# A change to a kernel

A Trainium2 kernel in raw Bass. Each change is traced through the code before it is run; then its result is given, and at the end why.

## The inputs

The reference program's inputs, by name, type and shape:

~~~text
L0_attn_x: float32 [4, 1024, 128]
L0_attn_Wq: float32 [128, 128]
L0_attn_bq: float32 [128]
L0_attn_Wk: float32 [128, 128]
L0_attn_bk: float32 [128]
L0_attn_Wv: float32 [128, 128]
L0_attn_bv: float32 [128]
L0_attn_Wo: float32 [128, 128]
L0_attn_bo: float32 [128]
L0_ffn_weight: float32 [128, 128]
L0_ffn_bias: float32 [128]
L0_ffn_delta_w: float32 [128, 4]
L0_ffn_delta_act: float32 [1]
~~~

## The kernel

This version passes the check below. Parts that the changes do not touch are left out, as marked.

~~~python
import math
from contextlib import ExitStack
import concourse.bass as bass
from concourse import mybir
F32 = mybir.dt.float32
BF16 = mybir.dt.bfloat16
I32 = mybir.dt.int32
ALU = mybir.AluOpType
ACT = mybir.ActivationFunctionType
AX = mybir.AxisListType
B, L, D = 4, 1024, 128
HEADS, HD = 16, 8
SLOTS = 4
HPS = HEADS // SLOTS
HALF = L // 2
KT = L // 128
HALVES = 2 * SLOTS
TOTAL_HALVES = B * HALVES
PAIRS = 16
LEAD = PAIRS + 8
TERMS = [(0, 0), (0, 1), (0, 2), (1, 0), (1, 1), (2, 0)]
PROD_ROWS = HD * len(TERMS)
BIAS_ROWS = 3
SHIFT_ROWS = 2
BIAS_END = PROD_ROWS + BIAS_ROWS
MAX_K = 128 - SHIFT_ROWS
VW = 32
BLK = 32
NBLK = D // BLK
FP4_MAX = 6.0
TINY = 1e-30
PREP_STEPS = 26
EPS = 1e-5
EXPONENT = 0x7F800000
ROUND = 1.5 * 2.0 ** 23 * 0.5
QSCALE = 1.0 / math.sqrt(HD)
V_TAIL = ["sums_inverted", "stats1", "moments1", "normed1", "amax", "amax_kept", "power", "scale", "inverse", "factor",
          "clipped", "exponents", "rounder", "stats2", "moments2", "normed2"]
G_TAIL = ["x_biased", "attended", "residual1", "var1", "rstd1", "z", "normed1_biased", "rounded_up", "rounded",
          "quantised", "residual2", "var2", "rstd2"]
ROUNDS = B + 1
V_LAST = ["sums_inverted", "attended", "residual1", "stats1", "moments1", "normed1", "amax", "amax_kept", "power", "scale",
          "inverse", "factor", "z", "clipped", "exponents", "rounder", "rounded_up", "rounded", "quantised", "residual2",
          "stats2", "moments2", "normed2"]
G_LAST = ["var1", "rstd1", "normed1_biased", "var2", "rstd2"]
NORM2 = V_LAST.index("residual2")
V_LAST_ORDER = ([(B - 1, step) for step in V_LAST[:NORM2]] + [(B, step) for step in V_LAST[:2]]
                + [(B - 1, step) for step in V_LAST[NORM2:]] + [(B, step) for step in V_LAST[2:]])
def v_tail(r, step):
    if isinstance(r, int) and r >= B - 1:
        return (B - 1) * len(V_TAIL) + V_LAST_ORDER.index((r, step)) + 1
    return r * len(V_TAIL) + V_TAIL.index(step) + 1
def g_tail(r, step):
    if isinstance(r, int) and r >= B - 1:
        if step == "x_biased":
            return (B - 1) * len(G_TAIL) + 1
        return (B - 1) * len(G_TAIL) + 1 + (r - (B - 1)) * len(G_LAST) + G_LAST.index(step) + 1
    return r * len(G_TAIL) + G_TAIL.index(step) + 1
EXPS = 2 * PAIRS
OWN_TURNS = 2
def exp_turn(h, e):
    return h * (EXPS + OWN_TURNS) + e + (OWN_TURNS if e >= EXPS // 2 and h < HALVES - 1 else 0)
def own_turn(h, n):
    return h * (EXPS + OWN_TURNS) + EXPS // 2 + n
EXP_TURNS = {exp_turn(h, e): (h, e) for h in range(HALVES) for e in range(EXPS)}
ROW_TURNS = HALVES * EXPS + (HALVES - 1) * OWN_TURNS
assert ROW_TURNS % 3 == 0
def own_work(h, n, first, last):
    return (not last, not last, not last, not first, not last, not first and n == 0, not first, False)[h]
def occupant(turn, first, last):
    p = turn - 3
    while p >= 0 and p not in EXP_TURNS:
        h, n = divmod(p, EXPS + OWN_TURNS)
        if own_work(h, n - EXPS // 2, first, last):
            return p
        p -= 3
    return p if p >= 0 or not first else None
def ahead(h, k):
    n = h * PAIRS + k + LEAD
    return n // PAIRS, n % PAIRS
def layer(nc, x, Wq, bq, Wk, bk, Wv, bv, Wo, bo, Wf, bf_, dw, da, bias_rows, one_rows, ident_f, ident_b, out):
    q_rows = nc.dram_tensor("query_rows", (B, PROD_ROWS, HEADS, L), BF16, kind="Internal").ap()
    k_rows = nc.dram_tensor("key_rows_scratch", (B, PROD_ROWS, HEADS, L), BF16, kind="Internal").ap()
    shift_dram = nc.dram_tensor("shift_scratch", (TOTAL_HALVES, 32, 128), BF16, kind="Internal").ap()
    inverse_dram = nc.dram_tensor("inverse_sums", (B, HEADS, L), F32, kind="Internal").ap()
    heads_dram = nc.dram_tensor("head_outputs", (B, SLOTS, 128, L), F32, kind="Internal").ap()
    ctx = ExitStack()
    with ctx:
        def sb(name, shape, dt=F32):
            return ctx.enter_context(nc.sbuf_tensor(name, shape, dt))
        def sem(name):
            return ctx.enter_context(nc.semaphore(name))
# ... lines 93 to 109 left out
        numer = sb("numer", [128, L])
        denom = sb("denom", [128, L])
        x_res = sb("x_res", [128, KT, D])
        res = sb("res", [128, KT, D])
# ... lines 114 to 143 left out
        psum = ctx.enter_context(nc.psum_tensor("psum", [128, 8, 512], F32))
        head_sum = psum[:, 7, :]
        def max_slot(k):
            return psum[:, 2 * (k % 2):2 * (k % 2) + 2, :]
        def ring(turn):
            return psum[:, 4 + turn % 3, :]
        w_loaded = sem("w_loaded")
        consts_loaded = sem("consts_loaded")
        x_loaded = sem("x_loaded")
        stack_loaded = [sem(f"stack_loaded{i}") for i in range(SLOTS)]
        consts_first, consts_rest = sem("consts_first"), sem("consts_rest")
        q_saved, k_saved = sem("q_saved"), sem("k_saved")
        shift_saved = sem("shift_saved")
        shift_loaded = [sem(f"shift_loaded{i}") for i in range(2)]
        heads_saved = [sem(f"heads_saved{i}") for i in range(2)]
        numer_loaded, sums_loaded = sem("numer_loaded"), sem("sums_loaded")
        inverse_saved, inverse_loaded = sem("inverse_saved"), sem("inverse_loaded")
        x_res_loaded = sem("x_res_loaded")
        res_free = sem("res_free")
        max_ready, max_taken = sem("max_ready"), sem("max_taken")
        scores_ready, probs_ready = sem("scores_ready"), sem("probs_ready")
        pv_done, heads_copied = sem("pv_done"), sem("heads_copied")
        shift_hi, shift_lo, shift_trn = sem("shift_hi"), sem("shift_lo"), sem("shift_trn")
        v_staged = sem("v_staged")
        xT_ready, xT_copied = sem("xT_ready"), sem("xT_copied")
        q_ready, q_copied, k_ready, k_copied = sem("q_ready"), sem("q_copied"), sem("k_ready"), sem("k_copied")
        v_ready, v_copied = sem("v_ready"), sem("v_copied")
        parts_v, parts_g = sem("parts_v"), sem("parts_g")
        tail_v, tail_g = sem("tail_v"), sem("tail_g")
        o_copied, f_copied = sem("o_copied"), sem("f_copied")
        o_ready, xqT_ready, xqT_copied, f_ready = sem("o_ready"), sem("xqT_ready"), sem("xqT_copied"), sem("f_ready")
        prep_v, prep_w, prep_wf, prep_act = sem("prep_v"), sem("prep_w"), sem("prep_wf"), sem("prep_act")
        ones_set, split0 = sem("ones_set"), sem("split0")
        zeros_first, zeros_rest = sem("zeros_first"), sem("zeros_rest")
        W_LOADS, CONST_LOADS = 16 * 5, 16 * 9
        ROW_EXPS = HALVES * EXPS
        LAST_READY = B - 1
        block = ctx.enter_context(nc.Block())
        @block.sync
        def _(sp):
            def load_x(nb):
                if isinstance(nb, int) and nb == 1:
                    sp.wait_ge(xT_ready, 1)
                elif not (isinstance(nb, int) and nb == 0):
                    sp.wait_ge(scores_ready, (nb - 1) * ROW_EXPS)
                sp.dma_start(x_in[:, :, :], x[nb, :, :].rearrange("(t p) d -> p t d", p=128)).then_inc(x_loaded, 16)
            def save_parts(nb, rows, parts, done):
                for t, term in enumerate(TERMS):
                    part = term[0] if rows is q_rows else term[1]
                    sp.dma_start(rows[nb, HD * t:HD * (t + 1), :, :].rearrange("d h t -> h d t"),
                                 parts[:, part, :]).then_inc(done, 16)
            def load_stack(nb, slot):
                if not (isinstance(nb, int) and nb == 0):
                    sp.wait_ge(scores_ready, (nb - 1) * ROW_EXPS + (2 * slot + 2) * EXPS)
                sp.wait_ge(q_saved, (nb + 1) * 16 * len(TERMS))
                sp.wait_ge(k_saved, (nb + 1) * 16 * len(TERMS))
                hs = slice(HPS * slot, HPS * (slot + 1))
                sp.dma_start(q_stack[0:PROD_ROWS, slot, :, :], q_rows[nb, :, hs, :]).then_inc(stack_loaded[slot], 16)
                sp.dma_start(k_stack[0:PROD_ROWS, slot, :, :], k_rows[nb, :, hs, :]).then_inc(stack_loaded[slot], 16)
            def load_consts(slots, done):
                sp.dma_start(q_stack[PROD_ROWS:BIAS_END, slots, :, :], one_rows[:, slots, :, :]).then_inc(done, 16)
                sp.dma_start(k_stack[PROD_ROWS:BIAS_END, slots, :, :], bias_rows[:, slots, :, :]).then_inc(done, 16)
                sp.dma_start(k_stack[MAX_K:128, slots, :, :], one_rows[0:SHIFT_ROWS, slots, :, :])\
                  .then_inc(done, 16)
            def place_shift(b, h):
                H = b * HALVES + h
# ... lines 210 to 217 left out
            def save_heads(b, h):
                sp.wait_ge(heads_copied, b * HALVES + h + 1)
                sp.dma_start(heads_dram[b, h // 2, :, (h % 2) * HALF:(h % 2 + 1) * HALF], heads_sb[:, h % 2, :])\
                  .then_inc(heads_saved[h % 2], 16)
            def load_residual(r, b, tiles):
                if not (isinstance(r, int) and r == 0):
                    if isinstance(r, int):
                        sp.wait_ge(tail_g, g_tail(r - 1, "residual2"))
                    else:
                        sp.wait_ge(max_taken, (r + 1) * (HALVES * PAIRS) + LEAD)
                a, z = tiles
                sp.dma_start(x_res[:, a:z, :], x[b, a * 128:z * 128, :].rearrange("(t p) d -> p t d", p=128))\
                  .then_inc(x_res_loaded, 16)
            def load_heads(r, b, tiles):
                a, z = tiles
                whole = z - a == KT
                for p in range(2):
                    if whole or p == a * 2 // KT:
                        sp.wait_ge(heads_saved[p], 16 * SLOTS * (b + 1))
                if not isinstance(r, int):
                    sp.wait_ge(scores_ready, (r + 1) * ROW_EXPS)
                elif 0 < r < B:
                    sp.wait_ge(tail_g, g_tail(r - 1, "rounded"))
                rows = heads_dram[b, :, :, a * 128:z * 128].rearrange("s (h r) t -> (s h) r t", r=VW)
                if whole:
                    sp.dma_start(sums_sb[:, :], rows[:, HD, :].rearrange("h (c t) -> h c t", c=8))\
                      .then_inc(sums_loaded, 16)
                else:
                    sp.dma_start(denom[:, a * 128:z * 128], rows[:, HD:2 * HD, :]).then_inc(sums_loaded, 16)
                sp.dma_start(numer[:, a * 128:z * 128], rows[:, 0:HD, :]).then_inc(numer_loaded, 16)
            def spread_inverse(r, b):
                sp.wait_ge(tail_v, v_tail(r, "sums_inverted"))
                sp.dma_start(inverse_dram[b, :, :].rearrange("h (c t) -> h c t", c=8), sums_sb[:, :])\
                  .then_inc(inverse_saved, 16)
                sp.wait_ge(inverse_saved, 16 * (r + 1))
                sp.dma_start(denom[:, :], inverse_dram[b, :, :].unsqueeze(1).broadcast_to([HEADS, HD, L]))\
                  .then_inc(inverse_loaded, 16)
            def store_out(r, b, tiles):
                sp.wait_ge(tail_v, v_tail(r, "normed2"))
                a, z = tiles
                sp.dma_start(out[b, a * 128:z * 128, :].rearrange("(t p) d -> p t d", p=128), res[:, a:z, :])\
                  .then_inc(res_free, 16)
            load_x(0)
# ... lines 261 to 284 left out
            def batch_row(b, first, last):
                nb, tb = b + 1, b - 1
                for h in range(HALVES):
                    if h == 0 and not last:
                        load_x(nb)
                    if h == 0 and not first:
                        load_stack(b, SLOTS - 1)
                        load_residual(tb, tb, ALL)
                    if h > 0:
                        save_heads(b, h - 1)
                    elif not first:
                        save_heads(tb, HALVES - 1)
                        load_heads(tb, tb, ALL)
                    if h == 1 and not first:
                        spread_inverse(tb, tb)
                    if h == 3 and not last:
                        sp.wait_ge(parts_g, 4 * b + 2)
                        save_parts(nb, q_rows, q_parts, q_saved)
                    if h == 4 and not last:
                        sp.wait_ge(parts_g, 4 * b + 4)
                        save_parts(nb, k_rows, k_parts, k_saved)
                    if h == 5 and not last:
                        load_stack(nb, 0)
                        load_stack(nb, 1)
                    if h == 6 and not last:
                        load_stack(nb, 2)
                    if h == HALVES - 1 and last:
                        load_residual(B - 1, B - 1, ALL)
                        load_heads(B - 1, B - 1, HALF0)
                    if h == HALVES - 1 and not first:
                        store_out(tb, tb, ALL)
                    if h < HALVES - 1:
                        place_shift(b, h + 1)
                    elif not last:
                        place_shift(nb, 0)
            batch_row(0, True, False)
            with sp.Fori(1, B - 1) as b:
                batch_row(b, False, False)
            batch_row(B - 1, False, True)
            save_heads(B - 1, HALVES - 1)
            load_heads(B, B - 1, HALF1)
            store_out(B - 1, B - 1, HALF0)
            store_out(B, B - 1, HALF1)
            sp.wait_ge(res_free, 16 * (ROUNDS + 1))
        @block.tensor
        def _(pe):
            def max_pair(b, h, k):
                slot, head, qt = h // 2, k // 4, k % 4
                q0 = (h % 2) * HALF + qt * 128
                m = (b * HALVES + h) * PAIRS + k
                if not isinstance(m, int) or m >= 2:
                    pe.wait_ge(max_taken, m - 1)
                for n in range(2):
# ... lines 338 to 367 left out
            def exp_half(h, k, n):
                slot, qh, kt, head = h // 2, h % 2, 2 * (k // 4) + n, k % 4
                nc.tensor.matmul(ring(exp_turn(h, 2 * k + n)), k_stack[:, slot, head, kt * 128:(kt + 1) * 128],
                                 q_stack[:, slot, head, qh * HALF:(qh + 1) * HALF], start=True, stop=True)\
                    .then_inc(scores_ready, 1)
            def weigh_values(b, h, kt):
                H = b * HALVES + h
                slot = h // 2
                pe.wait_ge(probs_ready, b * ROW_EXPS + h * EXPS + 2 * (4 * (kt // 2) + 3) + kt % 2 + 1)
                if kt == 0:
                    if h % 2 == 0:
                        pe.wait_ge(v_staged, b * SLOTS + slot + 1)
                    if not (isinstance(H, int) and H == 0):
                        pe.wait_ge(heads_copied, H)
# ... lines 382 to 387 left out
            def turn_x(nb, dst, n):
                pe.wait_ge(x_loaded, 16 * (nb + 1))
                for t in range(KT // 2):
                    mm = nc.tensor.transpose(dst[:, t * 128:(t + 1) * 128], x_in[:, n * KT // 2 + t, :], idf[:, :])
                mm.then_inc(xT_ready, 1)
            def project(nb, dst, n, w, ready):
                pe.wait_ge(xT_copied, 2 * nb + 2)
                nc.tensor.matmul(dst, wT[:, w, :], xT[:, n * 512:(n + 1) * 512], start=True, stop=True)\
                    .then_inc(ready, 1)
            def project_values(nb, dst, n):
                pe.wait_ge(xT_copied, 2 * nb + 2)
                for t in range(KT // 2):
                    t0 = (n * KT // 2 + t) * 128
                    mm = nc.tensor.matmul(dst[:, t * 128:(t + 1) * 128], xT[:, t0:t0 + 128], wT[:, 2, :],
                                          start=True, stop=True)
                mm.then_inc(v_ready, 1)
            def project_out(r, dst, tiles):
                if isinstance(r, int) and r >= B - 1:
                    pe.wait_ge(tail_v, v_tail(r, "attended"))
                else:
                    pe.wait_ge(tail_g, g_tail(r, "attended"))
                for n, t in enumerate(range(*tiles)):
                    mm = nc.tensor.matmul(dst[:, n * 128:(n + 1) * 128],
                                          numer[:, t * 128:(t + 1) * 128], wT[:, 3, :], start=True, stop=True)
                mm.then_inc(o_ready, 1)
            def turn_quantised(r, dst, tiles):
                if isinstance(r, int) and r >= B - 1:
                    pe.wait_ge(tail_v, v_tail(r, "quantised"))
                else:
                    pe.wait_ge(tail_g, g_tail(r, "quantised"))
                flat_dst = dst.bitcast(BF16)
                for n, t in enumerate(range(*tiles)):
                    mm = nc.tensor.transpose(flat_dst[:, n * 128:(n + 1) * 128], xq[:, t, :], idb[:, :])
                mm.then_inc(xqT_ready, 1)
# ... lines 422 to 449 left out
            def batch_row(b, first, last):
                nb, tb = b + 1, b - 1
                for h in range(HALVES):
                    for k in range(PAIRS):
                        mh, mk = ahead(h, k)
                        if mh < HALVES or not last:
                            mb, mh = (b, mh) if mh < HALVES else (nb, mh - HALVES)
                            if mk == 0 and mh % 2 == 0:
                                pe.wait_ge(stack_loaded[mh // 2], (mb + 1) * 16 * 2)
                                if first and h == 0:
                                    pe.wait_ge(consts_rest, 16 * 3)
                            max_pair(mb, mh, mk)
                        if k == 0:
                            pe.wait_ge(shift_loaded[h % 2], 16 * (b * SLOTS + h // 2 + 1))
                            if first and h == 0:
                                pe.wait_ge(prep_v, PREP_STEPS)
                        for n in range(2):
                            wait_bank(b, exp_turn(h, 2 * k + n), first, last)
                            exp_half(h, k, n)
                        if k == 1 or k == 3:
                            if h > 0:
                                weigh_values(b, h - 1, KT - 2 + k // 2)
                            elif not first:
                                weigh_values(tb, HALVES - 1, KT - 2 + k // 2)
                        if k >= 5 and k % 2 == 1:
                            weigh_values(b, h, (k - 5) // 2)
                        if last and h == HALVES - 1 and k == 12:
                            pe.wait_ge(max_taken, TOTAL_HALVES * PAIRS)
                            project_out(B - 1, psum[:, 0, :], (0, KT // 2))
                        if k == 7:
                            for n in range(2):
                                if not own_work(h, n, first, last):
                                    continue
                                turn = own_turn(h, n)
                                dst, half = ring(turn), (n * KT // 2, (n + 1) * KT // 2)
                                wait_bank(b, turn, first, last)
                                if h == 0:
                                    turn_x(nb, dst, n)
                                if h == 1:
                                    project(nb, dst, n, 0, q_ready)
                                if h == 2:
                                    project(nb, dst, n, 1, k_ready)
                                if h == 3:
                                    project_out(tb, dst, half)
                                if h == 4:
                                    project_values(nb, dst, n)
                                if h == 5:
                                    turn_quantised(tb, dst, (0, KT))
                                if h == 6:
                                    linear(tb, dst, half)
# ... lines 500 to 513 left out
        def _(act):
            def flat(t):
                return t.rearrange("p a b -> p (a b)")
            def half(t, n):
                return t[:, n * 512:(n + 1) * 512]
            def copy_xT(nb, src, n):
                act.wait_ge(xT_ready, 2 * nb + n + 1)
                if n == 0 and not (isinstance(nb, int) and nb == 0):
                    act.wait_ge(v_ready, 2 * nb)
                nc.scalar.activation(half(xT, n), src, ACT.Identity).then_inc(xT_copied, 1)
            def copy_q(nb, src, n):
                act.wait_ge(q_ready, 2 * nb + n + 1)
                nc.scalar.activation(half(q_full, n), src, ACT.Identity, bias=bias_cols[:, 2:3], scale=QSCALE)\
                    .then_inc(q_copied, 1)
            def copy_k(nb, src, n):
                act.wait_ge(k_ready, 2 * nb + n + 1)
                nc.scalar.activation(half(k_full, n), src, ACT.Identity, bias=bias_cols[:, 1:2]).then_inc(k_copied, 1)
            def copy_v(nb, src, n):
                act.wait_ge(v_ready, 2 * nb + n + 1)
                if n == 0 and not (isinstance(nb, int) and nb == 0):
                    act.wait_ge(v_staged, nb * SLOTS)
                nc.scalar.activation(half(flat(v_full[:, :, :]), n), src, ACT.Identity).then_inc(v_copied, 1)
            def copy_xqT(r, src, tiles):
                act.wait_ge(xqT_ready, r + 1)
                a, z = tiles
                nc.scalar.activation(xqT[:, a * 128:z * 128], src.bitcast(BF16)[:, 0:(z - a) * 128], ACT.Identity)\
                    .then_inc(xqT_copied, 1)
            def copy_o(r, src, n):
                act.wait_ge(o_ready, 2 * r + n + 1)
                if n == 0:
                    act.wait_ge(res_free, 16 * (r + 1))
                nc.scalar.activation(half(flat(res[:, :, :]), n), src, ACT.Identity).then_inc(o_copied, 1)
            def copy_f(r, src, n):
                act.wait_ge(f_ready, 2 * r + n + 1)
                nc.scalar.activation(half(flat(res[:, :, :]), n), src, ACT.Identity, scale=tweak[:, NBLK:NBLK + 1])\
                    .then_inc(f_copied, 1)
            def copy_heads(b, h):
                H = b * HALVES + h
                act.wait_ge(pv_done, (H + 1) * KT)
                if not (isinstance(H, int) and H < 2):
                    act.wait_ge(heads_saved[h % 2], 16 * (b * SLOTS + h // 2))
                nc.scalar.activation(heads_sb[:, h % 2, :], head_sum, ACT.Identity).then_inc(heads_copied, 1)
            for n in range(2):
# ... lines 557 to 570 left out
            def batch_row(b, first, last):
                nb, tb = b + 1, b - 1
                for h in range(HALVES):
                    H = b * HALVES + h
                    for k in range(PAIRS):
                        for n in range(2):
                            act.wait_ge(scores_ready, b * ROW_EXPS + h * EXPS + 2 * k + n + 1)
                            if n == 0 and not (first and h == 0):
                                act.wait_ge(pv_done, (H - 1) * KT + 2 * (k // 4) + 2)
                            nc.scalar.activation(probs[:, k, n, :], ring(exp_turn(h, 2 * k + n)), ACT.Exp)\
                                .then_inc(probs_ready, 1)
                        if k == 3 and h > 0:
                            copy_heads(b, h - 1)
                        if k == 3 and h == 0 and not first:
                            copy_heads(tb, HALVES - 1)
                        if k == 7:
                            for n in range(2):
                                if not own_work(h, n, first, last):
                                    continue
                                src = ring(own_turn(h, n))
                                if h == 0:
                                    copy_xT(nb, src, n)
                                if h == 1:
                                    copy_q(nb, src, n)
                                if h == 2:
                                    copy_k(nb, src, n)
                                if h == 3:
                                    copy_o(tb, src, n)
                                if h == 4:
                                    copy_v(nb, src, n)
                                if h == 5:
                                    copy_xqT(tb, src, (0, KT))
                                if h == 6:
                                    copy_f(tb, src, n)
# ... lines 605 to 612 left out
        def _(dve):
            def flat(t):
                return t.rearrange("p a b -> p (a b)")
            def blocks(t):
                return t.rearrange("p t (n e) -> p (t n) e", e=BLK)
            def take_pair(b, h, k):
                dve.wait_ge(max_ready, (b * HALVES + h) * PAIRS + k + 1)
                nc.vector.tensor_reduce(neg_max[:, h % 2, k:k + 1], flat(max_slot(k)), op=ALU.max, axis=AX.X,
                                        negate=True).then_inc(max_taken, 1)
            def shift_high(b, h):
                H = b * HALVES + h
                dve.wait_ge(max_taken, (H + 1) * PAIRS)
                if not (isinstance(H, int) and H == 0):
                    dve.wait_ge(shift_trn, H)
                nc.vector.tensor_copy(shift_parts[:, 0:PAIRS], neg_max[:, h % 2, :]).then_inc(shift_hi, 1)
            def shift_turn(b, h):
                H = b * HALVES + h
                dve.wait_ge(shift_lo, H + 1)
                if not (isinstance(H, int) and H == 0):
                    dve.wait_ge(shift_saved, 16 * H)
                nc.vector.transpose(shift_turned[:, :], shift_parts[:, :]).then_inc(shift_trn, 1)
            def q_hi(nb):
                dve.wait_ge(q_copied, 2 * nb + 2)
                dve.wait_ge(q_saved, nb * 16 * len(TERMS))
                nc.vector.tensor_copy(q_parts[:, 0, :], q_full[:, :]).then_inc(parts_v, 1)
            def q_mid(nb):
                dve.wait_ge(parts_g, 4 * (nb - 1) + 1)
                nc.vector.tensor_copy(q_parts[:, 1, :], rest[:, :]).then_inc(parts_v, 1)
            def k_hi(nb):
                dve.wait_ge(k_copied, 2 * nb + 2)
                dve.wait_ge(k_saved, nb * 16 * len(TERMS))
                nc.vector.tensor_copy(k_parts[:, 0, :], k_full[:, :]).then_inc(parts_v, 1)
            def k_mid(nb):
                dve.wait_ge(parts_g, 4 * (nb - 1) + 3)
                nc.vector.tensor_copy(k_parts[:, 1, :], rest[:, :]).then_inc(parts_v, 1)
            def invert_sums(r, tiles):
                dve.wait_ge(sums_loaded, 16 * (r + 1))
                if tiles == (0, KT):
                    nc.vector.reciprocal(sums_sb[:, :], sums_sb[:, :]).then_inc(tail_v, 1)
                else:
                    cols = slice(tiles[0] * 128, tiles[1] * 128)
                    nc.vector.reciprocal(denom[:, cols], denom[:, cols]).then_inc(tail_v, 1)
            def attended(r, tiles):
                dve.wait_ge(numer_loaded, 16 * (r + 1))
                dve.wait_ge(tail_v, v_tail(r, "sums_inverted"))
                cols = slice(tiles[0] * 128, tiles[1] * 128)
                nc.vector.tensor_tensor(numer[:, cols], numer[:, cols], denom[:, cols], ALU.mult).then_inc(tail_v, 1)
            def residual1(r, src, tiles):
                a, z = tiles
                dve.wait_ge(o_ready, LAST_READY + r + 1)
                dve.wait_ge(tail_g, g_tail(r, "x_biased"))
                if r == B - 1:
                    dve.wait_ge(res_free, 16 * (r + 1))
                nc.vector.tensor_tensor(flat(res[:, a:z, :]), src, flat(x_res[:, a:z, :]), ALU.add).then_inc(tail_v, 1)
            def row_stats(r, after, tiles, part=None):
                if isinstance(r, int) and r >= B - 1:
                    dve.wait_ge(tail_v, v_tail(r, after))
                else:
                    dve.wait_ge(tail_g, g_tail(r, after))
                for t in range(*(part or tiles)):
                    last = nc.vector.bn_stats(stats[:, t, :], res[:, t, :])
                if part is None or part[1] == tiles[1]:
                    last.then_inc(tail_v, 1)
            def row_moments(tiles):
                for t in range(*tiles):
                    last = nc.vector.bn_aggr(moments[:, t, :], stats[:, t, :])
                last.then_inc(tail_v, 1)
            def normalise(r, g_step, dst, tiles, part=None):
                dve.wait_ge(tail_g, g_tail(r, g_step))
                for t in range(*(part or tiles)):
                    last = nc.vector.tensor_scalar(dst[:, t, :], res[:, t, :], moments[:, t, 0:1], rstd[:, t:t + 1],
                                                   ALU.subtract, ALU.mult)
                if part is None or part[1] == tiles[1]:
                    last.then_inc(tail_v, 1)
            def block_amax(r, tiles):
                dve.wait_ge(tail_v, v_tail(r, "normed1"))
                a, z = tiles
                nc.vector.tensor_reduce(amax[:, a * NBLK:z * NBLK], blocks(normed[:, a:z, :]), op=ALU.max, axis=AX.X,
                                        apply_absolute_value=True).then_inc(tail_v, 1)
            def amax_kept(r, tiles):
                dve.wait_ge(tail_v, v_tail(r, "amax"))
                blk = slice(tiles[0] * NBLK, tiles[1] * NBLK)
                nc.vector.tensor_scalar(amax[:, blk], amax[:, blk], TINY, None, ALU.max).then_inc(tail_v, 1)
            def block_power(r, tiles):
                dve.wait_ge(tail_v, v_tail(r, "amax_kept"))
                blk = slice(tiles[0] * NBLK, tiles[1] * NBLK)
                nc.vector.tensor_scalar(power[:, blk].bitcast(I32), amax[:, blk].bitcast(I32), EXPONENT, None,
                                        ALU.bitwise_and).then_inc(tail_v, 1)
            def block_scale(r, tiles):
                dve.wait_ge(tail_v, v_tail(r, "power"))
                blk = slice(tiles[0] * NBLK, tiles[1] * NBLK)
                nc.vector.tensor_scalar(scale[:, blk], power[:, blk], 0.25, None, ALU.mult).then_inc(tail_v, 1)
            def block_inverse(r, tiles):
                dve.wait_ge(tail_v, v_tail(r, "scale"))
                blk = slice(tiles[0] * NBLK, tiles[1] * NBLK)
                nc.vector.reciprocal(inv[:, blk], scale[:, blk]).then_inc(tail_v, 1)
            def block_factor(r, tiles):
                dve.wait_ge(tail_v, v_tail(r, "inverse"))
                blk = slice(tiles[0] * NBLK, tiles[1] * NBLK)
                nc.vector.tensor_scalar(inv[:, blk], inv[:, blk], inv_tweak[:, 0:1], None, ALU.mult).then_inc(tail_v, 1)
            def clip(r, tiles):
                if isinstance(r, int) and r >= B - 1:
                    dve.wait_ge(tail_v, v_tail(r, "z"))
                else:
                    dve.wait_ge(tail_g, g_tail(r, "z"))
                zs = flat(z[:, tiles[0]:tiles[1], :])
                nc.vector.tensor_scalar(zs, zs, FP4_MAX, -FP4_MAX, ALU.min, ALU.max).then_inc(tail_v, 1)
            def exponents(r, tiles):
                dve.wait_ge(tail_v, v_tail(r, "clipped"))
                nc.vector.tensor_scalar(flat(rounder[:, tiles[0]:tiles[1], :]).bitcast(I32),
                                        flat(z[:, tiles[0]:tiles[1], :]).bitcast(I32),
                                        EXPONENT, None, ALU.bitwise_and).then_inc(tail_v, 1)
            def make_rounder(r, tiles):
                dve.wait_ge(tail_v, v_tail(r, "exponents"))
                rs = flat(rounder[:, tiles[0]:tiles[1], :])
                nc.vector.tensor_scalar(rs, rs, 1.0, ROUND, ALU.max, ALU.mult).then_inc(tail_v, 1)
            def residual2(r, src, tiles):
                a, z = tiles
                dve.wait_ge(f_ready, LAST_READY + r + 1)
                dve.wait_ge(tail_g, g_tail(r, "normed1_biased"))
                nc.vector.scalar_tensor_tensor(out=flat(res[:, a:z, :]), in0=src,
                                               scalar=tweak[:, NBLK:NBLK + 1], in1=flat(normed_b[:, a:z, :]),
                                               op0=ALU.mult, op1=ALU.add).then_inc(tail_v, 1)
            def last_make_z(r, tiles):
                dve.wait_ge(tail_v, v_tail(r, "factor"))
                a, e = tiles
                nc.vector.tensor_tensor(blocks(z[:, a:e, :]), blocks(normed[:, a:e, :]),
                                        inv[:, a * NBLK:e * NBLK].unsqueeze(2).broadcast_to([128, (e - a) * NBLK, BLK]),
                                        ALU.mult).then_inc(tail_v, 1)
            def last_round_up(r, tiles):
                dve.wait_ge(tail_v, v_tail(r, "rounder"))
                zs, rs = flat(z[:, tiles[0]:tiles[1], :]), flat(rounder[:, tiles[0]:tiles[1], :])
                nc.vector.tensor_tensor(zs, zs, rs, ALU.add).then_inc(tail_v, 1)
            def last_round_back(r, tiles):
                dve.wait_ge(tail_v, v_tail(r, "rounded_up"))
                zs, rs = flat(z[:, tiles[0]:tiles[1], :]), flat(rounder[:, tiles[0]:tiles[1], :])
                nc.vector.tensor_tensor(zs, zs, rs, ALU.subtract).then_inc(tail_v, 1)
            def last_quantised(r, tiles):
                dve.wait_ge(tail_v, v_tail(r, "rounded"))
                a, e = tiles
                nc.vector.tensor_tensor(blocks(xq[:, a:e, :]), blocks(z[:, a:e, :]),
                                        scale[:, a * NBLK:e * NBLK].unsqueeze(2).broadcast_to([128, (e - a) * NBLK, BLK]),
                                        ALU.mult).then_inc(tail_v, 1)
            done = [0]
            def chain(ins):
                done[0] += 1
                ins.then_inc(prep_v, 1)
                dve.wait_ge(prep_v, done[0])
            def split(full, parts):
                chain(nc.vector.tensor_copy(parts[:, 0, :], full[:, :]))
                chain(nc.vector.tensor_tensor(rest[:, :], full[:, :], parts[:, 0, :], ALU.subtract))
                chain(nc.vector.tensor_copy(parts[:, 1, :], rest[:, :]))
                nc.vector.tensor_tensor(parts[:, 2, :], rest[:, :], parts[:, 1, :], ALU.subtract).then_inc(split0, 1)
# ... lines 766 to 808 left out
            def batch_row(b, first, last):
                nb, tb = b + 1, b - 1
                all_tiles = (0, KT)
                for h in range(HALVES):
                    for k in range(PAIRS):
                        if (h, k) in ((3, 15), (6, 15)) and not first:
                            dve.wait_ge(tail_v, v_tail(tb, "stats1" if h == 3 else "stats2"))
                        mh, mk = ahead(h, k)
                        if mh < HALVES:
                            take_pair(b, mh, mk)
                        elif not last:
                            take_pair(nb, mh - HALVES, mk)
                        if h + 1 < HALVES or not last:
                            sb_, sh = (b, h + 1) if h + 1 < HALVES else (nb, 0)
                            if k == 8:
                                shift_high(sb_, sh)
                            if k == 9:
                                shift_turn(sb_, sh)
                        if not last:
                            if (h, k) == (2, 1):
                                q_hi(nb)
                            if (h, k) == (2, 4):
                                q_mid(nb)
                            if (h, k) == (3, 1):
                                k_hi(nb)
                            if (h, k) == (3, 4):
                                k_mid(nb)
                        if not first:
                            if (h, k) == (0, 15):
                                invert_sums(tb, all_tiles)
                            part = (2 * (k - 11), 2 * (k - 11) + 2)
                            if h in (3, 6) and 11 <= k <= 14:
                                row_stats(tb, "residual1" if h == 3 else "residual2", all_tiles, part)
                            if h in (3, 6) and k == 15:
                                row_moments(all_tiles)
                            part = (2 * (k - 1), 2 * (k - 1) + 2)
                            if h == 4 and 1 <= k <= 4:
                                normalise(tb, "rstd1", normed, all_tiles, part)
                            if h == 7 and 1 <= k <= 4:
                                normalise(tb, "rstd2", res, all_tiles, part)
                            if h == 4 and 5 <= k <= 10:
                                (block_amax, amax_kept, block_power, block_scale, block_inverse, block_factor)[k - 5](
                                    tb, all_tiles)
                            if (h, k) == (4, 13):
                                clip(tb, all_tiles)
                            if (h, k) == (4, 14):
                                exponents(tb, all_tiles)
                            if (h, k) == (4, 15):
                                make_rounder(tb, all_tiles)
            batch_row(0, True, False)
            with dve.Fori(1, B - 1) as b:
                batch_row(b, False, False)
            batch_row(B - 1, False, True)
            def up_to_quantised(r, src, tiles):
                row_stats(r, "residual1", tiles)
                dve.wait_ge(tail_v, v_tail(r, "stats1"))
                row_moments(tiles)
                normalise(r, "rstd1", normed, tiles)
                for step in (block_amax, amax_kept, block_power, block_scale, block_inverse, block_factor,
                             last_make_z, clip, exponents, make_rounder, last_round_up, last_round_back,
                             last_quantised):
                    step(r, tiles)
            def second_norm(r, src, tiles):
                residual2(r, src, tiles)
                row_stats(r, "residual2", tiles)
                dve.wait_ge(tail_v, v_tail(r, "stats2"))
                row_moments(tiles)
                normalise(r, "rstd2", res, tiles)
            first_half, second_half = (0, KT // 2), (KT // 2, KT)
            invert_sums(B - 1, first_half)
            attended(B - 1, first_half)
            residual1(B - 1, psum[:, 0, :], first_half)
            up_to_quantised(B - 1, psum[:, 0, :], first_half)
            invert_sums(B, second_half)
            attended(B, second_half)
            second_norm(B - 1, psum[:, 2, :], first_half)
            residual1(B, psum[:, 3, :], second_half)
            up_to_quantised(B, psum[:, 3, :], second_half)
            second_norm(B, psum[:, 5, :], second_half)
        @block.gpsimd
        def _(pool):
            def flat(t):
                return t.rearrange("p a b -> p (a b)")
            def blocks(t):
                return t.rearrange("p t (n e) -> p (t n) e", e=BLK)
            each = [128, KT * NBLK, BLK]
            def shift_low(b, h):
                H = b * HALVES + h
                pool.wait_ge(shift_hi, H + 1)
                nc.gpsimd.tensor_tensor(shift_parts[:, PAIRS:2 * PAIRS], neg_max[:, h % 2, :], shift_parts[:, 0:PAIRS],
                                        ALU.subtract).then_inc(shift_lo, 1)
            def q_rest(nb):
                pool.wait_ge(parts_v, 4 * (nb - 1) + 1)
                if not (isinstance(nb, int) and nb == 1):
                    pool.wait_ge(parts_g, 4 * (nb - 1))
                nc.gpsimd.tensor_tensor(rest[:, :], q_full[:, :], q_parts[:, 0, :], ALU.subtract).then_inc(parts_g, 1)
            def q_lo(nb):
                pool.wait_ge(parts_v, 4 * (nb - 1) + 2)
                nc.gpsimd.tensor_tensor(q_parts[:, 2, :], rest[:, :], q_parts[:, 1, :], ALU.subtract)\
                    .then_inc(parts_g, 1)
            def k_rest(nb):
                pool.wait_ge(parts_v, 4 * (nb - 1) + 3)
                pool.wait_ge(parts_g, 4 * (nb - 1) + 2)
                nc.gpsimd.tensor_tensor(rest[:, :], k_full[:, :], k_parts[:, 0, :], ALU.subtract).then_inc(parts_g, 1)
            def k_lo(nb):
                pool.wait_ge(parts_v, 4 * (nb - 1) + 4)
                nc.gpsimd.tensor_tensor(k_parts[:, 2, :], rest[:, :], k_parts[:, 1, :], ALU.subtract)\
                    .then_inc(parts_g, 1)
# ... lines 917 to 926 left out
            def x_biased(r):
                pool.wait_ge(x_res_loaded, 16 * (r + 1))
                nc.gpsimd.tensor_tensor(x_res[:, :, :], x_res[:, :, :],
                                        bias_all[:, 1:2, :].broadcast_to([128, KT, D]), ALU.add).then_inc(tail_g, 1)
            def attended(r):
                pool.wait_ge(numer_loaded, 16 * (r + 1))
                pool.wait_ge(inverse_loaded, 16 * (r + 1))
                nc.gpsimd.tensor_tensor(numer[:, :], numer[:, :], denom[:, :], ALU.mult).then_inc(tail_g, 1)
            def residual1(r):
                pool.wait_ge(o_copied, 2 * r + 2)
                pool.wait_ge(tail_g, g_tail(r, "x_biased"))
                nc.gpsimd.tensor_tensor(flat(res[:, :, :]), flat(res[:, :, :]), flat(x_res[:, :, :]), ALU.add)\
                    .then_inc(tail_g, 1)
            def residual2(r):
                pool.wait_ge(f_copied, 2 * r + 2)
                pool.wait_ge(tail_g, g_tail(r, "normed1_biased"))
                nc.gpsimd.tensor_tensor(flat(res[:, :, :]), flat(res[:, :, :]), flat(normed_b[:, :, :]), ALU.add)\
                    .then_inc(tail_g, 1)
            def root(r, v_step, g_step, tiles):
                t = slice(*tiles)
                pool.wait_ge(tail_v, v_tail(r, v_step))
                nc.gpsimd.tensor_tensor(var_eps[:, t], moments[:, t, 1], eps_t[:, t], ALU.add).then_inc(tail_g, 1)
                pool.wait_ge(tail_g, g_tail(r, g_step))
                nc.gpsimd.tensor_tensor(rstd[:, t], var_eps[:, t], minus_half[:, t], ALU.pow).then_inc(tail_g, 1)
            def make_z(r):
                pool.wait_ge(tail_v, v_tail(r, "factor"))
                nc.gpsimd.tensor_tensor(blocks(z[:, :, :]), blocks(normed), inv[:, :].unsqueeze(2).broadcast_to(each),
                                        ALU.mult).then_inc(tail_g, 1)
            def normed1_biased(r, tiles):
                t = slice(*tiles)
                pool.wait_ge(tail_v, v_tail(r, "normed1"))
                nc.gpsimd.tensor_tensor(normed_b[:, t, :], normed[:, t, :],
                                        bias_all[:, 2:3, :].broadcast_to([128, tiles[1] - tiles[0], D]), ALU.add)\
                    .then_inc(tail_g, 1)
            def round_up(r):
                pool.wait_ge(tail_v, v_tail(r, "rounder"))
                nc.gpsimd.tensor_tensor(flat(z[:, :, :]), flat(z[:, :, :]), flat(rounder[:, :, :]), ALU.add)\
                    .then_inc(tail_g, 1)
            def round_back(r):
                pool.wait_ge(tail_g, g_tail(r, "rounded_up"))
                nc.gpsimd.tensor_tensor(flat(z[:, :, :]), flat(z[:, :, :]), flat(rounder[:, :, :]), ALU.subtract)\
                    .then_inc(tail_g, 1)
            def quantised(r):
                pool.wait_ge(tail_g, g_tail(r, "rounded"))
                nc.gpsimd.tensor_tensor(blocks(xq), blocks(z[:, :, :]), scale[:, :].unsqueeze(2).broadcast_to(each),
                                        ALU.mult).then_inc(tail_g, 1)
            for stack in (q_stack, k_stack):
                nc.gpsimd.memset(stack[:, 1:SLOTS, :, :].rearrange("p s h t -> p (s h t)").bitcast(F32), 0.0)\
# ... lines 975 to 981 left out
            def batch_row(b, first, last):
                nb, tb = b + 1, b - 1
                for h in range(HALVES):
                    if h == 0 and not first:
                        x_biased(tb)
                    if h == 1 and not first:
                        stage_values(b, SLOTS - 1)
                    if h == 2 and not last:
                        q_rest(nb)
                        q_lo(nb)
                    if h == 3 and not last:
                        k_rest(nb)
                        k_lo(nb)
                    if h == 5 and not first:
                        round_up(tb)
                        round_back(tb)
                        quantised(tb)
                    if h < HALVES - 1:
                        shift_low(b, h + 1)
                    elif not last:
                        shift_low(nb, 0)
                    if h == 2 and not first:
                        attended(tb)
                    if h == 3 and not first:
                        residual1(tb)
                        root(tb, "moments1", "var1", (0, KT))
                    if h == 4 and not first:
                        make_z(tb)
                        normed1_biased(tb, (0, KT))
                    if h == 5 and not last:
                        stage_values(nb, 0)
                        stage_values(nb, 1)
                    if h == 6 and not first:
                        residual2(tb)
                        root(tb, "moments2", "var2", (0, KT))
                    if h == 7 and not last:
                        stage_values(nb, 2)
# ... lines 1019 to 1028 left out
def kernel(L0_attn_x, L0_attn_Wq, L0_attn_bq, L0_attn_Wk, L0_attn_bk, L0_attn_Wv, L0_attn_bv, L0_attn_Wo,
# ... lines 1030 to 1038 left out
    rows = []
# ... lines 1040 to 1052 left out
    ins = [nc.dram_tensor(n, a.shape, mybir.dt.from_np(a.dtype), kind="ExternalInput").ap() for n, a in arrays.items()]
    out = nc.dram_tensor("out", (B, L, D), F32, kind="ExternalOutput").ap()
# ... lines 1055 to 1058 left out
~~~

## The check

Each version is built for the chip and then run in the instruction-level simulator with its race detector on. The run must end, and the outputs must be finite and agree with the reference within bounds. A version can fail by a data race, a semaphore race, a deadlock, NaN or inf, wrong values, a read of memory that it has not written, or a refusal by the build. The simulator fills memory that was never written with NaN and refuses most reads of bytes that still belong to an earlier tile. The race detector takes semaphore waits and drains, with what follows from them, as order. Queue order serves between TensorE's matmuls and transposes, except in the row-tile case below; on another engine it does not order a compute instruction's write after an earlier compute instruction's read, whatever the distance. It also counts as data races, when nothing orders them, two engines on one PSUM bank and 32-partition quadrant, reads included; two matmuls from different row tiles of one tiling mode into one bank and quadrant; and two Pool instructions in which different Q7 cores both read or both write the same 16 partitions, the cores being counted from each operand's start partition. A wait on an engine's compute instruction covers its earlier compute instructions. Most reads of SBUF or PSUM bytes last written under another tensor's name are refused, padding included.

## Change 1, to the kernel above

~~~diff
--- before.py
+++ after.py
@@ -44,8 +44,9 @@
           "stats2", "moments2", "normed2"]
 G_LAST = ["var1", "rstd1", "normed1_biased", "var2", "rstd2"]
 NORM2 = V_LAST.index("residual2")
-V_LAST_ORDER = ([(B - 1, step) for step in V_LAST[:NORM2]] + [(B, step) for step in V_LAST[:2]]
-                + [(B - 1, step) for step in V_LAST[NORM2:]] + [(B, step) for step in V_LAST[2:]])
+V_LAST_ORDER = ([(B - 1, step) for step in V_LAST[:NORM2]] + [(B, step) for step in V_LAST[0:2]]
+                + [(B - 1, step) for step in V_LAST[NORM2:-1]] + [(B, step) for step in V_LAST[2:5]]
+                + [(B - 1, V_LAST[-1])] + [(B, step) for step in V_LAST[5:]])
 def v_tail(r, step):
     if isinstance(r, int) and r >= B - 1:
         return (B - 1) * len(V_TAIL) + V_LAST_ORDER.index((r, step)) + 1
@@ -178,6 +179,7 @@
         W_LOADS, CONST_LOADS = 16 * 5, 16 * 9
         ROW_EXPS = HALVES * EXPS
         LAST_READY = B - 1
+        HEADS_LOADED_B = 16 * (B + 2)
         block = ctx.enter_context(nc.Block())
         @block.sync
         def _(sp):
@@ -245,6 +247,19 @@
                 else:
                     sp.dma_start(denom[:, a * 128:z * 128], rows[:, HD:2 * HD, :]).then_inc(sums_loaded, 16)
                 sp.dma_start(numer[:, a * 128:z * 128], rows[:, 0:HD, :]).then_inc(numer_loaded, 16)
+            LATE = (SLOTS - 1) * HPS * HD
+            ROUND_B = slice(KT // 2 * 128, KT * 128)
+            def load_early_heads():
+                sp.wait_ge(heads_saved[1], 16 * (SLOTS * B - 1))
+                sp.wait_ge(tail_g, g_tail(B - 2, "rounded"))
+                rows = heads_dram[B - 1, 0:SLOTS - 1, :, ROUND_B].rearrange("s (h r) t -> (s h) r t", r=VW)
+                sp.dma_start(denom[0:LATE, ROUND_B], rows[:, HD:2 * HD, :]).then_inc(sums_loaded, 16)
+                sp.dma_start(numer[0:LATE, ROUND_B], rows[:, 0:HD, :]).then_inc(numer_loaded, 16)
+            def load_late_heads():
+                sp.wait_ge(heads_saved[1], 16 * SLOTS * B)
+                rows = heads_dram[B - 1, SLOTS - 1, :, ROUND_B].rearrange("(h r) t -> h r t", r=VW)
+                sp.dma_start(denom[LATE:128, ROUND_B], rows[:, HD:2 * HD, :]).then_inc(sums_loaded, 16)
+                sp.dma_start(numer[LATE:128, ROUND_B], rows[:, 0:HD, :]).then_inc(numer_loaded, 16)
             def spread_inverse(r, b):
                 sp.wait_ge(tail_v, v_tail(r, "sums_inverted"))
                 sp.dma_start(inverse_dram[b, :, :].rearrange("h (c t) -> h c t", c=8), sums_sb[:, :])\
@@ -311,6 +326,7 @@
                     if h == HALVES - 1 and last:
                         load_residual(B - 1, B - 1, ALL)
                         load_heads(B - 1, B - 1, HALF0)
+                        load_early_heads()
                     if h == HALVES - 1 and not first:
                         store_out(tb, tb, ALL)
                     if h < HALVES - 1:
@@ -322,7 +338,7 @@
                 batch_row(b, False, False)
             batch_row(B - 1, False, True)
             save_heads(B - 1, HALVES - 1)
-            load_heads(B, B - 1, HALF1)
+            load_late_heads()
             store_out(B - 1, B - 1, HALF0)
             store_out(B, B - 1, HALF1)
             sp.wait_ge(res_free, 16 * (ROUNDS + 1))
@@ -646,14 +662,14 @@
                 dve.wait_ge(parts_g, 4 * (nb - 1) + 3)
                 nc.vector.tensor_copy(k_parts[:, 1, :], rest[:, :]).then_inc(parts_v, 1)
             def invert_sums(r, tiles):
-                dve.wait_ge(sums_loaded, 16 * (r + 1))
+                dve.wait_ge(sums_loaded, HEADS_LOADED_B if isinstance(r, int) and r == B else 16 * (r + 1))
                 if tiles == (0, KT):
                     nc.vector.reciprocal(sums_sb[:, :], sums_sb[:, :]).then_inc(tail_v, 1)
                 else:
                     cols = slice(tiles[0] * 128, tiles[1] * 128)
                     nc.vector.reciprocal(denom[:, cols], denom[:, cols]).then_inc(tail_v, 1)
             def attended(r, tiles):
-                dve.wait_ge(numer_loaded, 16 * (r + 1))
+                dve.wait_ge(numer_loaded, HEADS_LOADED_B if r == B else 16 * (r + 1))
                 dve.wait_ge(tail_v, v_tail(r, "sums_inverted"))
                 cols = slice(tiles[0] * 128, tiles[1] * 128)
                 nc.vector.tensor_tensor(numer[:, cols], numer[:, cols], denom[:, cols], ALU.mult).then_inc(tail_v, 1)
@@ -859,32 +875,35 @@
             with dve.Fori(1, B - 1) as b:
                 batch_row(b, False, False)
             batch_row(B - 1, False, True)
-            def up_to_quantised(r, src, tiles):
+            def to_moments1(r, src, tiles):
+                residual1(r, src, tiles)
                 row_stats(r, "residual1", tiles)
                 dve.wait_ge(tail_v, v_tail(r, "stats1"))
                 row_moments(tiles)
+            def to_moments2(r, src, tiles):
+                residual2(r, src, tiles)
+                row_stats(r, "residual2", tiles)
+                dve.wait_ge(tail_v, v_tail(r, "stats2"))
+                row_moments(tiles)
+            def to_quantised(r, tiles):
                 normalise(r, "rstd1", normed, tiles)
                 for step in (block_amax, amax_kept, block_power, block_scale, block_inverse, block_factor,
                              last_make_z, clip, exponents, make_rounder, last_round_up, last_round_back,
                              last_quantised):
                     step(r, tiles)
-            def second_norm(r, src, tiles):
-                residual2(r, src, tiles)
-                row_stats(r, "residual2", tiles)
-                dve.wait_ge(tail_v, v_tail(r, "stats2"))
-                row_moments(tiles)
-                normalise(r, "rstd2", res, tiles)
             first_half, second_half = (0, KT // 2), (KT // 2, KT)
             invert_sums(B - 1, first_half)
             attended(B - 1, first_half)
-            residual1(B - 1, psum[:, 0, :], first_half)
-            up_to_quantised(B - 1, psum[:, 0, :], first_half)
+            to_moments1(B - 1, psum[:, 0, :], first_half)
+            to_quantised(B - 1, first_half)
             invert_sums(B, second_half)
             attended(B, second_half)
-            second_norm(B - 1, psum[:, 2, :], first_half)
-            residual1(B, psum[:, 3, :], second_half)
-            up_to_quantised(B, psum[:, 3, :], second_half)
-            second_norm(B, psum[:, 5, :], second_half)
+            to_moments2(B - 1, psum[:, 2, :], first_half)
+            to_moments1(B, psum[:, 3, :], second_half)
+            normalise(B - 1, "rstd2", res, first_half)
+            to_quantised(B, second_half)
+            to_moments2(B, psum[:, 5, :], second_half)
+            normalise(B, "rstd2", res, second_half)
         @block.gpsimd
         def _(pool):
             def flat(t):
~~~

### Trace

1. The hunks in order.
 - `V_LAST_ORDER`: moves `normed2` of round B-1 behind `residual1`, `stats1` and `moments1` of round B; affects `tail_v` targets.
 - `HEADS_LOADED_B = 16 * (B + 2)` = 96, a wait value for `sums_loaded` and `numer_loaded`.
 - `load_early_heads` and `load_late_heads`: DMAs from `heads_dram[3]` into `denom` and `numer`, columns 512:1024, partitions 0:96 and 96:128.
 - SP row: `load_early_heads()` follows `load_heads(B - 1, B - 1, HALF0)` at h = 7 of the last row.
 - SP end: `load_late_heads()` replaces `load_heads(B, B - 1, HALF1)`.
 - DVE: `invert_sums` and `attended` wait for 96 when r = B.
 - DVE end: new function split and the order of `normalise(B - 1, "rstd2", ...)`.

2. Does the `tail_v` numbering match the instructions? `V_LAST` has 23 names; `V_LAST[:NORM2]` has 19. The order is: B-1 steps up to `quantised` (19), B `sums_inverted` and `attended` (2), B-1 `residual2`, `stats2`, `moments2` (3), B `residual1`, `stats1`, `moments1` (3), B-1 `normed2` (1), then B from `normed1` (18). Sum 46 = 2 * 23. With the base 3 * 16 = 48, `normed2` of B-1 is 48 + 28 = 76. DVE issues `to_moments2(B - 1)`, `to_moments1(B)`, `normalise(B - 1, "rstd2")`, `to_quantised(B)`, `to_moments2(B)`, `normalise(B)`, one increment per named step. The numbering agrees.

3. Can the new DVE order lock up? `to_moments1(B)` needs `o_ready` at 3 + 4 + 1 = 8, whose `project_out` waits on B's `attended`, already issued earlier, and x_biased from the tail's start. It does not need `normed2` of B-1. `normalise(B - 1)` needs `rstd2`, produced after `moments2` of B-1, earlier on DVE. Pool's tail calls are left out, but `G_LAST` is unchanged and gives B-1 first, then B; every DVE step those want now comes no later relative to them. The PE code for banks 2, 3 and 5 is left out too. No printed cycle appears.

4. Do the interleaved halves touch the same bytes? `residual1(B)` writes `res[:, 4:8, :]`, stats and moments tiles 4:8; `normalise(B - 1)` reads and writes `res` tiles 0:4 with moments 0:4 and rstd 0:4. They are disjoint. `row_moments` still follows its `stats` wait in both new functions. `store_out(B - 1)` waits for value 76, and that increment sits on the last `tensor_scalar`.

5. Are the new DMA shapes and source rows right? `LATE` = 3 * 4 * 8 = 96. Early source: `heads_dram[3, 0:3, :, 512:1024]` becomes [12, 32, 512]; rows 0:8 and 8:16 give 96 rows of 512, matching partitions 0:96. Late source: slot 3, [4, 32, 512], gives 32 rows for 96:128. Columns 512:1024 are the odd halves. The wait `heads_saved[1] >= 16 * 15` = 240 covers 15 odd saves, the last being h = 5 of batch 3, issued at SP's h = 6. The sixteenth, h = 7, is issued later by SP itself, so it cannot help to reach 240. Late waits for 256. The data sources are properly ordered.

6. Can the early destination still be in use? `tail_g >= g_tail(2, "rounded")` is the increment of Pool's `round_back(2)`, the last reader of `denom` (as `rounder`), and comes after Pool's `attended(2)` and after the `residual1(2)` chain that consumed PE's read of `numer`. The write into these columns is safe, and HALF0 touches only 0:512.

7. Count `sums_loaded`. Rounds 0, 1, 2 give 48. HALF0 gives 64, early 80, late 96. DVE's round-B wait for 96 needs every increment, so that one is exact. `numer_loaded` counts the same way.

8. What can meet the round B-1 wait? `invert_sums(B - 1, first_half)` does `dve.wait_ge(sums_loaded, 16 * (r + 1))` = 64. SP now issues at h = 7, in a row: HALF0 `denom` (`sums_loaded`), HALF0 `numer`, then two waits on `heads_saved[1]` and `tail_g`, then early `denom` (`sums_loaded`), early `numer`. Do those waits imply that HALF0 has landed? Reaching 240 comes from saves issued before HALF0. `tail_g` "rounded" of round 2 was already waited on in `load_heads(3)`, since 0 < 3 < 4. Neither depends on `sums_loaded`, so both DMAs are in flight together.

9. Could queue order save it? Both are on SP. The Trainium skill's DMA page says that a DMA's semaphore is raised by up to 16 engines that finish independently, that completion is not FIFO per issuing engine, and that two in-flight DMAs sharing one semaphore can fill each other's count. So 48 plus, say, 10 from HALF0 and 6 from early reaches 64 while parts of `denom[:, 0:512]` are still unwritten, and the reciprocal then reads them.

10. Was the old second load ordered against that wait? The old `load_heads(B)` needed `heads_saved[1]` at 256, hence `heads_copied` at 32, hence the final `pv_done`. PE at last row, h = 7, k = 12 runs `project_out(B - 1)`, which waits on `v_tail(3, "attended")`; that increment follows DVE's waits for 64 on both semaphores. PE issues the last `weigh_values` only afterwards. The old increments therefore came after the waits had passed. The late load keeps this chain, because it also needs 256. The early load needs only 240 and lacks the chain.

11. Same test for `numer_loaded`: `attended(B - 1)` waits for 64, while early `numer` can add up to 16 beside HALF0's increments. The same fault, second site.

12. Weighing: numbering, shapes, sources and destinations hold. The unordered early increments exist in every build, since no wait separates them from the wait for 64. The missing data order on `denom` and `numer` is a consequence of the ambiguous wait, so the semaphore race is expected as the first report. Forecast: a semaphore race on `sums_loaded`, with `numer_loaded` behind it.

Verdict before the run: it fails with a semaphore race (chance of passing: 5 in 100).

### Result

The version failed with a semaphore race.

~~~text
SemaphoreRace: DVE (I-9672) waits for semaphore $117 sums_loaded >= 64, which can be met by SP (I-564) (incremented it to 64) and also by SP (I-568) (incremented it to 80): on hardware the wait may pass after either.
~~~

## Trying a fix

Steps 8 to 10 found it: SP I-564 is the HALF0 `denom` load that brings `sums_loaded` to 64, I-568 the early one, counted to 80. Step 11 names the twin on `numer_loaded`. Order of the early loads after both HALF0 increments is one cure; two waits supply it.

~~~diff
--- before.py
+++ after.py
@@ -252,4 +252,6 @@
             def load_early_heads():
                 sp.wait_ge(heads_saved[1], 16 * (SLOTS * B - 1))
+                sp.wait_ge(sums_loaded, 16 * B)
+                sp.wait_ge(numer_loaded, 16 * B)
                 sp.wait_ge(tail_g, g_tail(B - 2, "rounded"))
                 rows = heads_dram[B - 1, 0:SLOTS - 1, :, ROUND_B].rearrange("s (h r) t -> (s h) r t", r=VW)
~~~

SP issues the early loads only after both counts have reached 64, so their increments follow those that DVE's waits for 64 count. HALF0 is issued before these waits and needs nothing after them, so no cycle arises. The totals stay 96, exact for round B, and the late loads also follow SP's waits. The remaining risk is a fault hidden behind the first, likely in the reordered tail with the left-out PE and Pool code; the printed dependencies show none. Chance of passing: 91 in 100.

The patched version passed the check.

The run confirms the two added waits together; neither was tested alone, and the patched version was not run on a chip. The fault is cured, and the early loads still precede the last head save. Given up is the overlap of the early loads with HALF0's landing, order that their disjoint columns do not need; SP also holds `store_out(tb, tb, ALL)` behind the waits. The printed lines show no further place.

## Why change 1 failed

For a wait for at least a count, an increment that the wait did not count is safe if it is ordered after the wait or after the increments that the wait counted; the early increments had neither. In the passing kernel the need for `heads_saved[1]` at 256 put the second load after the wait. The patch supplies the other order: SP waits until both counts are 64. A chip would be exposed too: by the Trainium skill's DMA page, two DMAs in flight on one semaphore can fill each other's count, so the reciprocal could read stale `denom`.

The trace in hindsight. The forecast was right, and steps 8 to 10 decided it. Step 8's "Neither depends on `sums_loaded`" is too wide: "rounded" of round 2 does follow that round's wait for 48, and so does the count of 240, since PE's `project_out(tb, dst, half)` at h = 3 of the last row waits on `attended` of round 2. Neither follows HALF0's increment. Step 3 rested partly on left-out Pool and PE tail lines; the patched version keeps the new DVE order and ran to its end in the simulator. Step 11's second site follows from the code but was not reported; the patched version waits there as well.

To carry over. When an increment of a shared semaphore is moved earlier, as here by splitting a DMA load, check that every lower wait on that semaphore has provably passed, or that the increments it counts have landed, before the moved increment can start; an exact final total does not protect the intermediate waits.
